# A change to a kernel

A Trainium2 kernel in raw Bass. Each change is traced through the code before it is run; then its result is given, and at the end why.

## The inputs

From the reference program:

~~~python
kernel_name = 'mk_seq_preln_d2_jaxref_r4_c357a1'
~~~

The reference program's inputs, by name, type and shape:

~~~text
L0_attn_x: float32 [4, 1024, 256]
L0_attn_Wp: float32 [256, 256]
L0_attn_bp: float32 [256]
L0_attn_Wq: float32 [256, 256]
L0_attn_bq: float32 [256]
L0_attn_Wk: float32 [256, 256]
L0_attn_bk: float32 [256]
L0_attn_Wv: float32 [256, 256]
L0_attn_bv: float32 [256]
L0_attn_Wo: float32 [256, 256]
L0_attn_bo: float32 [256]
L0_ffn_router_w: float32 [256, 8]
L0_ffn_router_b: float32 [8]
L0_ffn_expert_up: float32 [8, 1024, 256]
L0_ffn_expert_down: float32 [8, 256, 1024]
L1_attn_Wq: float32 [1024, 256]
L1_attn_Wk: float32 [1024, 256]
L1_attn_Wv: float32 [1024, 256]
L1_attn_Wa: float32 [1024, 256]
L1_attn_ba: float32 [1024]
L1_attn_Wb: float32 [16, 256]
L1_attn_bb: float32 [16]
L1_attn_Wg: float32 [16, 256]
L1_attn_bg: float32 [16]
L1_attn_WaR: float32 [1024, 256]
L1_attn_baR: float32 [1024]
L1_attn_Wo: float32 [256, 1024]
L1_attn_ln_w: float32 [256]
L1_attn_ln_b: float32 [256]
L1_ffn_w_gate: float32 [704, 256]
L1_ffn_w_up: float32 [704, 256]
L1_ffn_w_down: float32 [256, 704]
~~~

## The kernel

This version passes the check below. Parts that the changes do not touch are left out, as marked.

~~~python
from contextlib import ExitStack
import numpy as np
import concourse.bass as bass
from concourse import mybir
ALU = mybir.AluOpType
ACT = mybir.ActivationFunctionType
F32 = mybir.dt.float32
BF16 = mybir.dt.bfloat16
U32 = mybir.dt.uint32
AX = mybir.AxisListType.X
P = 128
D = 256
KD = D // P
LN_EPS = 1e-5
class Chain:
    def __init__(self, eng, sem, per_trip=0):
        self.eng, self.sem, self.base, self.per_trip, self.n, self.trip = eng, sem, 0, per_trip, 0, None
# ... lines 18 to 24 left out
    def link(self, ins, apart=False):
        self.n += 1
        ins.then_inc(self.sem, 1)
        at = self.base + self.n
        at = at if self.trip is None else self.trip * self.per_trip + at
        if apart and self.trip is not None:
            wait_apart(self.eng, self.sem, at)
        else:
            self.eng.wait_ge(self.sem, at)
def wait_apart(eng, sem, at):
    eng.wait_ge(sem, at)
    eng.nop(nofuse=True)
class Scope:
    def __init__(self, nc, stack, tag):
        self.nc, self.stack, self.tag = nc, stack, tag
    def sb(self, name, shape, dt=F32):
        return self.stack.enter_context(self.nc.sbuf_tensor(f"{self.tag}_{name}", shape, dt))
    def psum(self, name, cols=512):
        return self.stack.enter_context(self.nc.psum_tensor(f"{self.tag}_{name}", [P, cols], F32))
    def sem(self, name):
        return self.stack.enter_context(self.nc.semaphore(f"{self.tag}_{name}"))
def rows(ap2, n):
    return ap2.partition_broadcast(P)
def local_attention(nc, x_in, consts, w, x_out, B, S, H):
    DH = D // H
# ... lines 50 to 55 left out
    with ExitStack() as stack:
# ... lines 57 to 73 left out
        loaded = m.sem("loaded"); x_loaded = [m.sem(f"x_loaded{i}") for i in range(2)]
        var_ready = m.sem("var_ready"); rstd_ready = m.sem("rstd_ready"); z_ready = m.sem("z_ready")
        zT_psum = m.sem("zT_psum"); zT_ready = m.sem("zT_ready"); xp_psum = m.sem("xp_psum"); xp_ready = m.sem("xp_ready")
        halo_ready = m.sem("halo_ready"); win_ready = m.sem("win_ready"); qkv_psum = m.sem("qkv_psum"); kv_used = m.sem("kv_used")
        kv_copied = m.sem("kv_copied"); dve_chain = m.sem("dve_chain"); xb_ready = m.sem("xb_ready")
        scored = m.sem("scored"); exp_ready = m.sem("exp_ready"); o_ready = m.sem("o_ready"); oT_psum = m.sem("oT_psum")
        oT_ready = m.sem("oT_ready"); proj_psum = m.sem("proj_psum"); y_ready = m.sem("y_ready"); stored = [m.sem(f"stored{i}") for i in range(UN)]
        x2_loaded = [m.sem(f"x2_loaded{i}") for i in range(UN)]
# ... lines 82 to 85 left out
        def _(sp):
# ... lines 87 to 98 left out
            sp.wait_ge(xp_ready, KD * NT * B)
            with sp.Fori(0, TRIPS2) as i:
# ... lines 101 to 103 left out
                for u in range(UN):
                    sp.wait_ge(y_ready, i * UN + u + 1)
                    sp.dma_start(x_out[bass.ds(i * (UN * P) + u * P, P), :], y[:, u, :]).then_inc(stored[u], 16)
            for u in range(UN):
                sp.wait_ge(stored[u], 16 * TRIPS2)
# ... lines 109 to 116 left out
        def _(dve):
            c = Chain(dve, dve_chain)
            dve.wait_ge(loaded, 16 * LOADS)
            with dve.Fori(0, TRIPS) as i:
                c.enter(i, 4)
                for u in range(2):
# ... lines 123 to 125 left out
                    nc.vector.tensor_scalar(ve[:, u, :], mv[:, u, 1:2], LN_EPS, None, ALU.add).then_inc(var_ready, 1)
                    dve.wait_ge(rstd_ready, i * 2 + u + 1)
                    dve.wait_ge(zT_psum, i * 2)
                    nc.vector.tensor_scalar(z[:, u, :], x[:, u, :], mv[:, u, 0:1], rstd[:, u, :], ALU.subtract, ALU.mult).then_inc(z_ready, 1)
                c.leave(TRIPS)
            def attend(i, u):
# ... lines 132 to 138 left out
                nc.vector.tensor_tensor(sc[:], sc[:], mx[:].unsqueeze(1).to_broadcast([P, 3, H]), ALU.subtract).then_inc(scored, 1)
                dve.wait_ge(x2_loaded[u], i * 16 + 16)
                nc.vector.tensor_tensor(xb[:, u, :], x[:, u, :], bo[:], ALU.add).then_inc(xb_ready, 1)
# ... lines 142 to 154 left out
                nc.vector.tensor_tensor(o[:, u, :], osum[:, u, :], bv[:], ALU.add).then_inc(o_ready, 1)
            def result(i, u):
                dve.wait_ge(proj_psum, i * UN + (u + 1))
                dve.wait_ge(stored[u], i * 16)
                nc.vector.tensor_tensor(y[:, u, :], ps_o[u % 2][:, 0:D], xb[:, u, :], ALU.add).then_inc(y_ready, 1)
# ... lines 160 to 165 left out
        def _(act):
            act.wait_ge(loaded, 16 * LOADS)
            with act.Fori(0, B) as b:
                with act.Fori(0, NT // 2) as i:
                    for u in range(2):
                        n = b * NT + i * 2 + u
                        act.wait_ge(zT_psum, n + 1)
                        nc.scalar.copy(zT[:, u], ps_t[u][:, 0:D].rearrange("p (k t) -> p k t", k=KD)).then_inc(zT_ready, 1)
# ... lines 174 to 177 left out
            act.wait_ge(xp_ready, KD * NT * B)
            by_batch = xpT[:].rearrange("p k (b s) -> p k b s", b=B)
            nc.scalar.copy(by_batch[:, :, :, 0:1], by_batch[:, :, :, S:S + 1]).then_inc(halo_ready, 1)
            nc.scalar.copy(by_batch[:, :, :, S + 1:S + 2], by_batch[:, :, :, 1:2]).then_inc(halo_ready, 1)
            act.wait_ge(halo_ready, 2)
            def copy_qkv(t, u):
                act.wait_ge(kv_used, t * UN)
                for j in range(4):
                    act.wait_ge(qkv_psum, t * (4 * UN) + (4 * u + j + 1))
                    dst, src = (qraw[:, u, :], ps_q[:, 0:D]) if j == 0 else (kv[:, u, j - 1, :], ps_kv[j - 1][:])
                    nc.scalar.copy(dst, src).then_inc(kv_copied, 1)
# ... lines 189 to 191 left out
            def copy_oT(t, u):
                act.wait_ge(oT_psum, t * UN + (u + 1))
                nc.scalar.copy(oT[:, u], ps_t[u % 2][:, 0:D].rearrange("p (k t) -> p k t", k=KD)).then_inc(oT_ready, 1)
            with act.Fori(0, B) as b:
                with act.Fori(0, NT // UN) as i:
                    t = b * (NT // UN) + i
                    act.wait_ge(qkv_psum, t * (4 * UN))
                    for u in range(UN):
                        nc.scalar.copy(win[:, u], xpT[:, :, bass.ds(b * SW + i * (UN * P) + u * P, P + 2)]).then_inc(win_ready, 1)
# ... lines 201 to 204 left out
        def _(pe):
# ... lines 206 to 220 left out
            pe.wait_ge(xp_ready, KD * NT * B)
# ... lines 222 to 242 left out
def mixture_of_experts(nc, x_in, consts, w, x_out, T, E, F):
    TT = 512
    ST = TT // P
# ... lines 246 to 248 left out
    with ExitStack() as stack:
# ... lines 250 to 252 left out
        rw = m.sb("rw", [P, KD, E]); rb = m.sb("rb", [P, E])
# ... lines 254 to 262 left out
        loaded = m.sem("loaded"); w_loaded = [m.sem(f"w_loaded{e}") for e in range(E)]
        x_loaded = [m.sem(f"x_loaded{b}") for b in range(2)]; var_ready = m.sem("var_ready"); rstd_ready = m.sem("rstd_ready"); z_ready = m.sem("z_ready")
        zT_psum = m.sem("zT_psum"); zT_ready = m.sem("zT_ready"); logit_psum = m.sem("logit_psum"); shifted = m.sem("shifted")
        exp_ready = m.sem("exp_ready"); chain = m.sem("chain"); up_psum = m.sem("up_psum"); h_ready = m.sem("h_ready")
        down_psum = m.sem("down_psum"); added = m.sem("added"); stored = [m.sem(f"stored{b}") for b in range(2)]
# ... lines 268 to 277 left out
        def _(sp):
# ... lines 279 to 287 left out
            def tile(i, b, trip, last):
                if not last:
                    sp.wait_ge(stored[1 - b], (trip + b) * 16)
                    load_x(i + 1, 1 - b)
                sp.wait_ge(added, (i + 1) * (E * ST))
                sp.dma_start(x_out[bass.ds(i * TT, TT), :].rearrange("(s p) d -> p s d", p=P), acc[:, b]).then_inc(stored[b], 16)
            every_tile(sp, tile)
            for b in range(2):
                sp.wait_ge(stored[b], 16 * (TRIPS // 2))
        @block.gpsimd
        def _(pool):
            pool.wait_ge(loaded, 16 * LOADS)
            with pool.Fori(0, TRIPS) as i:
                pool.wait_ge(var_ready, i + 1)
                nc.gpsimd.tensor_tensor(rstd[:], ve[:], mhalf[:].to_broadcast([P, ST]), ALU.pow).then_inc(rstd_ready, 1)
        @block.vector
        def _(dve):
            c = Chain(dve, chain)
            dve.wait_ge(loaded, 16 * LOADS)
            def norm(i, b, trip):
# ... lines 308 to 314 left out
                nc.vector.tensor_scalar(ve[:], mv[:, :, 1], LN_EPS, None, ALU.add).then_inc(var_ready, 1)
                dve.wait_ge(rstd_ready, i + 1)
                for s in range(ST):
                    nc.vector.tensor_scalar(z[:, s, :], acc[:, b, s, :], mv[:, s, 0:1], rstd[:, s:s + 1], ALU.subtract, ALU.mult).then_inc(z_ready, 1)
            def shift(i):
# ... lines 320 to 323 left out
                nc.vector.tensor_tensor(lm[:], lg[:], sm[:].unsqueeze(2).to_broadcast([P, ST, E]), ALU.subtract).then_inc(shifted, 1)
# ... lines 325 to 338 left out
            def tile(i, b, trip, last):
                for e in range(E):
# ... lines 341 to 347 left out
                    for s in range(ST):
                        dve.wait_ge(down_psum, i * (E * ST) + (e * ST + s + 1))
                        if e > 0:
                            dve.wait_ge(added, i * (E * ST) + ((e - 1) * ST + s + 1))
                        nc.vector.scalar_tensor_tensor(acc[:, b, s, :], ps_dn[s][:, 0:D], comb[:, b, s, e:e + 1], acc[:, b, s, :],
                                                       ALU.mult, ALU.add).then_inc(added, 1)
# ... lines 354 to 364 left out
        def _(act):
            def copy_zT(i, b):
                for k in range(KD):
                    act.wait_ge(zT_psum, i * KD + (k + 1))
                    nc.scalar.copy(zT[:, b, k, :], ps_t[:]).then_inc(zT_ready, 1)
# ... lines 370 to 372 left out
            def tile(i, b, trip, last):
                for e in range(E):
                    if e >= 2:
                        act.wait_ge(down_psum, i * (E * ST) + (e - 1) * ST)
# ... lines 377 to 387 left out
        def _(pe):
# ... lines 389 to 398 left out
            def down_products(i, e):
                pe.wait_ge(h_ready, i * (E * FB) + (e + 1) * FB)
                for s in range(ST):
                    pe.wait_ge(added, i * (E * ST) + max((e - 1) * ST + s + 1, 0))
# ... lines 403 to 406 left out
            def transposes(i):
                pe.wait_ge(shifted, i)
                for k in range(KD):
                    if k > 0:
                        pe.wait_ge(zT_ready, i * KD + k)
                    for s in range(ST):
                        pe.wait_ge(z_ready, i * ST + (s + 1))
                        ins = nc.tensor.transpose(ps_t[:, s * P:(s + 1) * P], z[:, s, k * P:(k + 1) * P], ident[:])
                    ins.then_inc(zT_psum, 1)
            def logits(i, b):
                pe.wait_ge(zT_ready, (i + 1) * KD)
                for s in range(ST):
                    for k in range(KD):
                        ins = nc.tensor.matmul(ps_t[:, s * E:(s + 1) * E], zT[:, b, k, s * P:(s + 1) * P], rw[:, k, :],
                                               start=(k == 0), stop=(k == KD - 1))
                ins.then_inc(logit_psum, 1)
            def tile(i, b, trip, last):
                for e in range(E):
                    if not last and e == TRANSPOSE_AT:
                        transposes(i + 1)
                    elif not last and e == LOGITS_AT:
# ... lines 428 to 435 left out
C = 32
HG = 4
def delta_consts():
    row = np.arange(P)
    b, s = row // C, row % C
    t = np.arange(C)
    same = b[:, None] == b[None, :]
    upto = same & (s[:, None] <= s[None, :])
    first_half = same & (s[:, None] < C // 2)
    cum = -(upto.astype(np.float32) - first_half.astype(np.float32))
    nb = P // C
    ends = np.zeros((P, 2, nb), np.float32)
    for j in range(nb):
        ends[(b == j) & (s < C // 2), 0, j] = -1.0
        ends[(b == j) & (s >= C // 2), 1, j] = -1.0
# ... lines 451 to 455 left out
    return {"cum": cum.astype(np.float32), "ends": ends.reshape(P, 2 * nb), "mask": mask.reshape(P, 4 * C), "eye": eye}
def delta_attention(nc, x_in, consts, w, x_out, B, S, H, DH):
    DI = H * DH
    NHP = H // 2
    NCH = S // C
    NG = H // HG
    GW = HG * DH
    with ExitStack() as stack:
        m = Scope(nc, stack, "da")
        ident = m.sb("ident", [P, P]); mhalf = m.sb("mhalf", [P, 1])
        cum = m.sb("cum", [P, P]); ends = m.sb("ends", [P, 2 * B]); mask = m.sb("mask", [P, 4 * C]); eye = m.sb("eye", [P, C])
        wx = m.sb("wx", [P, KD, 5, DI]); wbg = m.sb("wbg", [P, KD, 2 * H]); wo = m.sb("wo", [P, NHP, D])
        ba = m.sb("ba", [P, 2, DI]); bbg = m.sb("bbg", [P, 2 * H]); lnw = m.sb("lnw", [P, D]); lnb = m.sb("lnb", [P, D])
        x = m.sb("x", [P, D]); z = m.sb("z", [P, D]); xz = m.sb("xz", [P, D]); xn = m.sb("xn", [P, D]); xnT = m.sb("xnT", [P, KD, P])
        st = m.sb("st", [P, 2, 6]); mv = m.sb("mv", [P, 2, 2]); ve = m.sb("ve", [P, 2]); rstd = m.sb("rstd", [P, 2])
        e = m.sb("e", [P, 2, DI])
        sp = m.sb("sp", [P, 2, DI])
        eG = m.sb("eG", [P, 2, DI]); eGn = m.sb("eGn", [P, 2, DI])
        k = m.sb("k", [P, DI]); v = m.sb("v", [P, DI]); q = m.sb("q", [P, DI]); tmp = m.sb("tmp", [P, DI])
        ss = m.sb("ss", [P, H]); ssm = m.sb("ssm", [P, H]); kinv = m.sb("kinv", [P, H])
        bg = m.sb("bg", [P, 2 * H]); bge = m.sb("bge", [P, 2 * H]); sig = m.sb("sig", [P, 2 * H]); nsig = m.sb("nsig", [P, 2 * H])
# ... lines 477 to 486 stand in the diff
                 "krb_ready krm_ready ft_psum ft_act chain act_chain state_scaled decay_ready end_kept cleared gram_psum mask_done gram_ready dbl_psum y_ready w_psum w_ready part_psum "
                 "u_psum u_ready pu_psum wr_ready ds_psum s_updated ur_psum ur_ready o_psum o_ready dr_psum r_updated oT_psum oT_ready "
                 "out_psum out_ready stored xz_ready").split()
        (loaded, x_loaded, var_ready, rstd_ready, z_ready, xn_ready, xT_psum, xT_ready, proj_psum, a_ready, k_ready, sq_ready, ss_ready, kinv_ready,
         e_ready, sp_ready, bg_ready, bge_ready, sig_ready, q_ready, v_ready, g_ready, fac_ready, kb_ready, kprev_ready, km_ready, bv_ready, qp_ready,
         krb_ready, krm_ready, ft_psum, ft_act, chain, act_chain, state_scaled, decay_ready, end_kept, cleared, gram_psum, mask_done, gram_ready, dbl_psum, y_ready, w_psum, w_ready, part_psum,
         u_psum, u_ready, pu_psum, wr_ready, ds_psum, s_updated, ur_psum, ur_ready, o_psum, o_ready, dr_psum, r_updated, oT_psum, oT_ready,
         out_psum, out_ready, stored, xz_ready) = [m.sem(n) for n in names]
        per_head = lambda a: a.rearrange("p (h d) -> p h d", d=DH)
        over_head = lambda a, n=H: a.unsqueeze(2).to_broadcast([P, n, DH])
        LEVELS = 5
        HJ = HG // 2
# ... lines 499 to 504 stand in the diff
        ORDER = (("G", 0), "W0", "V0", ("G", 1), ("D", 0, 0), "U0", ("D", 0, 1), ("D", 1, 0), "W1", "I0", ("D", 1, 1), "S0",
                 ("D", 2, 0), ("D", 2, 1), "U1", ("D", 3, 0), "I1", ("D", 3, 1), "S1", ("D", 4, 0), ("D", 4, 1))
        LN_AT = (2, 8, 14)
        gram_at = lambda i, g, rec: i * (2 * NG) + (2 * g + rec + 1)
        dbl_at = lambda i, g, lvl, rec: i * (10 * NG) + (10 * g + 2 * lvl + rec + 1)
        y_at = lambda i, g, lvl, rec: i * (10 * NG) + (10 * g + 2 * lvl + rec + 1)
        once = lambda i, g: i * NG + (g + 1)
        LOADS = 18
        block = stack.enter_context(nc.Block())
        chunk_rows = lambda a, i, b: a[bass.ds(i * C + b * S, C), :]
        def every_chunk(eng, chunk):
            with eng.Fori(0, NCH - 1) as i:
                chunk(i, False)
            chunk(NCH - 1, True)
        @block.sync
        def _(sp_):
# ... lines 521 to 529 left out
            def load_x(i):
                for b in range(B):
                    sp_.dma_start(x[b * C:(b + 1) * C, :], chunk_rows(x_in, i, b)).then_inc(x_loaded, 16)
            def chunk(i, last):
                if not last:
                    sp_.wait_ge(xz_ready, i + 1)
                    load_x(i + 1)
                sp_.wait_ge(out_ready, i + 1)
                for b in range(B):
                    sp_.dma_start(chunk_rows(x_out, i, b), y[b * C:(b + 1) * C, :]).then_inc(stored, 16)
            load_x(0)
            every_chunk(sp_, chunk)
            sp_.wait_ge(stored, 16 * B * NCH)
        @block.gpsimd
        def _(pool):
# ... lines 545 to 549 left out
            def chunk(i, last):
                pool.wait_ge(z_ready, i + 1)
                pool.wait_ge(out_ready, i)
                nc.gpsimd.tensor_tensor(xz[:], x[:], z[:], ALU.add).then_inc(xz_ready, 1)
                pool.wait_ge(ss_ready, i + 1)
                nc.gpsimd.tensor_tensor(kinv[:], ssm[:], mhalf[:].to_broadcast([P, H]), ALU.pow).then_inc(kinv_ready, 1)
                pool.wait_ge(v_ready, i + 1)
                pool.wait_ge(sig_ready, i * 2 + 2)
                pool.wait_ge(fac_ready, i * 2 + 2)
                nc.gpsimd.tensor_tensor(per_head(bv), per_head(v[:]), over_head(sig[:, 0:H]), ALU.mult).then_inc(bv_ready, 1)
                pool.wait_ge(q_ready, i + 1)
                for rec in range(2):
# ... lines 562 to 573 stand in the diff
                    norms(i + 1)
            norms(0)
            pool.wait_ge(cleared, 1)
            every_chunk(pool, chunk)
# ... lines 578 to 585 stand in the diff
            def gram_mask(i, g, rec):
                lo = 0 if rec == 0 else C
                dve.wait_ge(gram_psum, gram_at(i, g, rec))
                for q_ in range(2):
                    ins = nc.vector.tensor_tensor(gm[:, rec, g % 2, q_, :, lo:3 * C], gram_ps[:, q_, :, lo:3 * C],
                                                  mask[:, lo:3 * C].unsqueeze(1).to_broadcast([P, HJ, 3 * C - lo]), ALU.mult)
                ins.then_inc(mask_done, 1)
                dve.wait_ge(mask_done, gram_at(i, g, rec))
                c.link(nc.vector.transpose(nn[:, rec], gm[:, rec, g % 2, :, :, C:2 * C]))
                nc.vector.tensor_tensor(db[:, rec, 0, :, :, 1, :], nn[:, rec], eye[:].unsqueeze(1).unsqueeze(1).to_broadcast([P, 2, HJ, C]), ALU.add).then_inc(gram_ready, 1)
            def powers(i, g, lvl, rec):
                dve.wait_ge(dbl_psum, dbl_at(i, g, lvl, rec))
                out = power_ps[rec]
                if lvl > 0:
                    last = lvl == LEVELS - 1
                    ins = nc.vector.tensor_tensor(nn[:, rec] if last else db[:, rec, lvl % 2, :, :, 1, :], db[:, rec, (lvl - 1) % 2, :, :, 1, :], out[:, :, :, 1, :], ALU.add)
# ... lines 602 to 607 left out
            def add_bv(i, g):
                dve.wait_ge(w_psum, once(i, g))
                nc.vector.tensor_tensor(W[:, 0], wu_ps[:, :, 0], by_head(bv[:, g * GW:(g + 1) * GW]), ALU.add).then_inc(w_ready, 1)
            def clipped(i, g):
                dve.wait_ge(pu_psum, once(i, g))
                gamma = sig[:, H + g * HG:H + (g + 1) * HG].rearrange("p (j q) -> p q j", q=2).unsqueeze(3).to_broadcast([P, 2, HJ, DH])
                c.link(nc.vector.tensor_tensor(r[:], by_head(v[:, g * GW:(g + 1) * GW]), po_ps[:, :, 0], ALU.subtract))
                c.link(nc.vector.tensor_scalar(r[:], r[:], 1.0, -1.0, ALU.min, ALU.max))
                c.link(nc.vector.tensor_tensor(r[:], r[:], gamma, ALU.mult))
# ... lines 617 to 624 stand in the diff
                    c.link(nc.vector.bn_aggr(mv[:, n], st[:, n]))
                    nc.vector.tensor_scalar(ve[:, n:n + 1], mv[:, n, 1:2], LN_EPS, None, ALU.add).then_inc(var_ready, 1)
                if step == 0:
                    dve.wait_ge(x_loaded, i * (16 * B) + 16 * B)
                    variance(0, x)
                elif step == 1:
                    dve.wait_ge(rstd_ready, i * 2 + 1)
                    dve.wait_ge(xz_ready, i)
                    nc.vector.tensor_scalar(z[:], x[:], mv[:, 0, 0:1], rstd[:, 0:1], ALU.subtract, ALU.mult).then_inc(z_ready, 1)
                    dve.wait_ge(z_ready, i + 1)
                    variance(1, z)
                else:
                    dve.wait_ge(rstd_ready, i * 2 + 2)
                    dve.wait_ge(xT_psum, i)
                    c.link(nc.vector.tensor_scalar(xn[:], z[:], mv[:, 1, 0:1], rstd[:, 1:2], ALU.subtract, ALU.mult))
                    c.link(nc.vector.tensor_tensor(xn[:], xn[:], lnw[:], ALU.mult))
                    nc.vector.tensor_tensor(xn[:], xn[:], lnb[:], ALU.add).then_inc(xn_ready, 1)
            def chunk(i, last):
                for rec in range(2):
                    dve.wait_ge(proj_psum, i * 9 + (rec + 1))
                    nc.vector.tensor_tensor(sp[:, rec], pair[rec][:], ba[:, rec], ALU.add).then_inc(a_ready, 1)
                dve.wait_ge(sq_ready, i + 1)
                c.link(nc.vector.tensor_reduce(ss[:], per_head(tmp[:]), AX, ALU.add))
                nc.vector.tensor_scalar(ssm[:], ss[:], 1e-24, None, ALU.max).then_inc(ss_ready, 1)
                dve.wait_ge(proj_psum, i * 9 + 4)
                nc.vector.tensor_tensor(bg[:], pair[3][:, 256:256 + 2 * H], bbg[:], ALU.add).then_inc(bg_ready, 1)
                dve.wait_ge(bge_ready, i + 1)
                c.link(nc.vector.tensor_scalar(bge[:], bge[:], 1.0, None, ALU.add))
                nc.vector.reciprocal(sig[:], bge[:]).then_inc(sig_ready, 1)
                dve.wait_ge(sig_ready, i * 2 + 1)
                nc.vector.tensor_scalar(nsig[:], sig[:], -1.0, None, ALU.mult).then_inc(sig_ready, 1)
                dve.wait_ge(proj_psum, i * 9 + 5)
                dve.wait_ge(ft_psum, i * 7)
                nc.vector.tensor_copy(q[:], pair[0][:]).then_inc(q_ready, 1)
                dve.wait_ge(proj_psum, i * 9 + 6)
                nc.vector.tensor_copy(v[:], pair[1][:]).then_inc(v_ready, 1)
                dve.wait_ge(kinv_ready, i + 1)
                dve.wait_ge(sig_ready, i * 2 + 2)
                c.link(nc.vector.tensor_tensor(per_head(k[:]), per_head(k[:]), over_head(kinv[:]), ALU.mult))
                for rec in range(2):
                    dve.wait_ge(g_ready, i * 4 + 2 * rec + 1)
                    c.link(nc.vector.tensor_tensor(tmp[:], eG[:, rec], k[:], ALU.mult))
                    nc.vector.tensor_tensor(per_head(Kb[:, rec]), per_head(tmp[:]), over_head(nsig[:, rec * H:(rec + 1) * H]), ALU.mult).then_inc(kb_ready, 1)
                    if rec == 0:
                        c.link(nc.vector.scalar_tensor_tensor(Kprev, e[:, 0], 1.0, tmp[:], ALU.add, ALU.mult))
                    dve.wait_ge(g_ready, i * 4 + 2 * rec + 2)
                    nc.vector.tensor_tensor(Km[:, rec], eGn[:, rec], k[:], ALU.mult).then_inc(km_ready, 1)
                for slot in range(NG + 1):
                    g, s = slot, slot - 1
                    for at, what in enumerate(ORDER):
                        if slot == 2 and not last and at in LN_AT:
                            layer_norms(i + 1, LN_AT.index(at))
                        if what[0] in "GD":
                            if g >= NG:
                                continue
                            if what[0] == "G":
                                gram_mask(i, g, what[1])
                            else:
                                powers(i, g, what[1], what[2])
                        elif s >= 0:
                            if what == "W0":
                                if s == 0:
                                    dve.wait_ge(bv_ready, i + 1)
                                add_bv(i, s)
                            elif what == "I0":
                                clipped(i, s)
                            elif what[0] == "S":
                                update(i, s, int(what[1]))
                dve.wait_ge(out_psum, i + 1)
                dve.wait_ge(stored, i * (16 * B))
                nc.vector.tensor_tensor(y[:], pair[1][:, 0:D], xz[:], ALU.add).then_inc(out_ready, 1)
            for step in range(3):
                layer_norms(0, step)
            with dve.Fori(0, NCH - 1) as i:
                c.enter(i, 40)
                chunk(i, False)
                c.leave(NCH - 1)
            chunk(NCH - 1, True)
        @block.scalar
# ... lines 704 to 712 stand in the diff
            def chunk(i, last):
                act.wait_ge(proj_psum, i * 9 + 3)
                nc.scalar.copy(k[:], pair[2][:]).then_inc(k_ready, 1)
                nc.scalar.activation(tmp[:], pair[2][:], ACT.Square).then_inc(sq_ready, 1)
                act.wait_ge(bg_ready, i + 1)
                nc.scalar.activation(bge[:], bg[:], ACT.Exp, scale=-1.0).then_inc(bge_ready, 1)
                for rec in range(2):
                    act.wait_ge(a_ready, i * 2 + (rec + 1))
                    nc.scalar.activation(e[:, rec], sp[:, rec], ACT.Exp, scale=-1.0).then_inc(e_ready, 1)
# ... lines 722 to 724 left out
                for rec in range(2):
                    act.wait_ge(proj_psum, i * 9 + (7 + rec))
                    nc.scalar.activation(eG[:, rec], pair[2 + rec][:], ACT.Exp).then_inc(g_ready, 1)
                    nc.scalar.activation(eGn[:, rec], pair[2 + rec][:], ACT.Exp, scale=-1.0).then_inc(g_ready, 1)
                act.wait_ge(proj_psum, i * 9 + 9)
                for rec in range(2):
                    nc.scalar.activation(fac[:, rec].rearrange("p a b c -> p (a b c)"), pair[0][:, rec * 512:rec * 512 + NHP * 2 * B], ACT.Exp).then_inc(fac_ready, 1)
                for n, dst in ((0, FS[:, :, 1, :]), (1, FS[:, :, 0, :]), (2, FK[:, 0]), (3, FS[:, :, 2, :]), (4, FR[:, :, 0, :]), (5, FK[:, 1]), (6, FR[:, :, 1, :])):
                    act.wait_ge(ft_psum, i * 7 + (n + 1))
                    nc.scalar.copy(dst, pair[n % 4][:].rearrange("p (h t) -> p h t", t=P)).then_inc(ft_act, 1)
                for s in range(NG):
                    copy_u(i, s, 0)
                    copy_u(i, s, 1)
                    act.wait_ge(o_psum, once(i, s))
                    nc.scalar.copy(by_head(o[:, s * GW:(s + 1) * GW]), po_ps[:, :, 1]).then_inc(o_ready, 1)
                act.wait_ge(oT_psum, i + 1)
                nc.scalar.copy(oT, pair[0][:].rearrange("p (h t) -> p h t", t=P)).then_inc(oT_ready, 1)
# ... lines 742 to 747 left out
        def _(pe):
            mm = nc.tensor.matmul
            apart = lambda sem, at: wait_apart(pe, sem, at)
            heads = [(b, q_, j) for j in range(HJ) for q_ in range(2) for b in range(B)]
            rows_of = lambda b: slice(b * C, (b + 1) * C)
            feat = lambda q_: slice(DH * q_, DH * (q_ + 1))
            def gram(i, g, rec):
                F = (FS, FR)[rec]
                lo = 0 if rec == 0 else 1
                for b, q_, j in heads:
                    f, hp, rw = feat(q_), g * HJ + j, rows_of(b)
                    ins = mm(gram_ps[rw, q_, j, lo * C:3 * C], FK[f, rec, hp, rw], F[f, hp, lo - rec:3 - rec, rw], start=True, stop=True)
                ins.then_inc(gram_psum, 1)
            def double(i, g, lvl, rec):
                if lvl == 0:
                    apart(gram_ready, gram_at(i, g, rec))
                    apart(y_ready, i * (10 * NG) + 10 * g)
                else:
                    apart(y_ready, y_at(i, g, lvl - 1, rec))
                for b, q_, j in heads:
                    rw = rows_of(b)
                    out = power_ps[rec][rw, q_, j]
                    if lvl == 0:
                        ins = mm(out[:, 0, :], gm[rw, rec, g % 2, q_, j, C:2 * C], nn[rw, rec, q_, j], start=True, stop=True)
                    else:
                        lo = 1 if lvl == LEVELS - 1 else 0
                        ins = mm(out[:, lo:2, :], dbT[rw, rec, q_, j], db[rw, rec, (lvl - 1) % 2, q_, j, lo:2, :], start=True, stop=True)
                ins.then_inc(dbl_psum, 1)
            def state_w(i, g, rec):
                if rec == 0:
                    apart(ur_ready, i * NG + g)
                else:
                    apart(u_ready, once(i, g))
# ... lines 781 to 798 stand in the diff
                for b, q_, j in heads:
                    rw = rows_of(b)
                    ins = mm(wu_ps[rw, q_, 2 + rec, j], TT[rw, rec, g % 2, q_, j], W[rw, rec, q_, j], start=True, stop=True)
                ins.then_inc((u_psum, ur_psum)[rec], 1)
            def inner_parts(i, g, rec):
                apart((u_ready, ur_ready)[rec], once(i, g))
                for b, q_, j in heads:
# ... lines 806 to 820 stand in the diff
                    for kk in range(KD):
                        ins = mm(out[:, half * 512:(half + 1) * 512], xnT[:, kk, :], wx[:, kk, j, half * 512:(half + 1) * 512], start=(kk == 0), stop=(kk == KD - 1))
                ins.then_inc(proj_psum, 1)
            def transpose_x(i):
                pe.wait_ge(xn_ready, i + 1)
                for kk in range(KD):
                    ins = nc.tensor.transpose(pair[3][:, kk * P:(kk + 1) * P], xn[:, kk * P:(kk + 1) * P], ident[:])
                ins.then_inc(xT_psum, 1)
            def chunk(i, last):
                pe.wait_ge(xT_ready, i + 1)
                project(pair[0], 0, 0)
                pe.wait_ge(out_ready, i)
                project(pair[1], 1, 0)
                project(pair[2], 2, 0)
                for kk in range(KD):
                    ins = mm(pair[3][:, 256:256 + 2 * H], xnT[:, kk, :], wbg[:, kk, :], start=(kk == 0), stop=(kk == KD - 1))
                ins.then_inc(proj_psum, 1)
                pe.wait_ge(a_ready, i * 2 + 1)
                project(pair[0], 3, 0)
                pe.wait_ge(a_ready, i * 2 + 2)
                project(pair[1], 4, 0)
                pe.wait_ge(sq_ready, i + 1)
                pe.wait_ge(bg_ready, i + 1)
                for rec in range(2):
                    pe.wait_ge(sp_ready, i * 2 + (rec + 1))
                    for half in range(2):
                        ins = mm(pair[2 + rec][:, half * 512:(half + 1) * 512], cum[:], sp[:, rec, half * 512:(half + 1) * 512], start=True, stop=True)
                    ins.then_inc(proj_psum, 1)
                pe.wait_ge(q_ready, i + 1)
                for rec in range(2):
                    for hp in range(NHP):
                        ins = mm(pair[0][:, rec * 512 + hp * 2 * B:rec * 512 + (hp + 1) * 2 * B], sp[:, rec, hp * P:(hp + 1) * P], ends[:], start=True, stop=True)
                ins.then_inc(proj_psum, 1)
                for n, (src, ready) in enumerate((
                        (Kb[:, 0], [(kb_ready, i * 2 + 1), (fac_ready, i * 2 + 2)]), (Kprev, [(km_ready, i * 2 + 1), (v_ready, i + 1)]),
                        (Km[:, 0], [(km_ready, i * 2 + 1), (g_ready, i * 4 + 2)]), (Qp[0], [(qp_ready, i * 2 + 1), (g_ready, i * 4 + 4)]),
                        (Kb[:, 1], [(kb_ready, i * 2 + 2), (ft_act, i * 7 + 1)]), (Km[:, 1], [(km_ready, i * 2 + 2), (ft_act, i * 7 + 2)]),
                        (Qp[1], [(qp_ready, i * 2 + 2), (ft_act, i * 7 + 3)]))):
                    for sem, at in ready:
                        pe.wait_ge(sem, at)
                    for hp in range(NHP):
                        ins = nc.tensor.transpose(pair[n % 4][:, hp * P:(hp + 1) * P], src[:, hp * P:(hp + 1) * P], ident[:])
                    ins.then_inc(ft_psum, 1)
                pe.wait_ge(ft_act, i * 7 + 7)
                for slot in range(NG + 1):
                    g, s = slot, slot - 1
                    if slot == 1:
                        apart(state_scaled, i * 2 + 2)
                    for what in ORDER:
                        if what[0] in "GD":
                            if g >= NG:
                                continue
                            if what[0] == "D":
                                double(i, g, what[1], what[2])
                                continue
                            apart(*((r_updated, i * NG + max(s, 0)) if what[1] == 0 else (mask_done, gram_at(i, g, 0))))
                            gram(i, g, what[1])
                        elif s >= 0:
                            rec = int(what[1])
                            if what[0] == "S" and rec == 0:
                                apart(mask_done, gram_at(i, min(g, NG - 1), 1))
                            {"W": state_w, "V": state_parts, "U": solve, "I": inner_parts, "S": state_update}[what[0]](i, s, rec)
                pe.wait_ge(r_updated, (i + 1) * NG)
                pe.wait_ge(o_ready, (i + 1) * NG)
                for hp in range(NHP):
                    ins = nc.tensor.transpose(pair[0][:, hp * P:(hp + 1) * P], o[:, hp * P:(hp + 1) * P], ident[:])
                ins.then_inc(oT_psum, 1)
                if not last:
                    transpose_x(i + 1)
                pe.wait_ge(oT_ready, i + 1)
                for hp in range(NHP):
                    ins = mm(pair[1][:, 0:D], oT[:, hp, :], wo[:, hp, :], start=(hp == 0), stop=(hp == NHP - 1))
                ins.then_inc(out_psum, 1)
            pe.wait_ge(loaded, 16 * LOADS)
# ... lines 895 to 898 left out
def fp4_feed_forward(nc, x_in, consts, w, x_out, T, I):
    IC = -(-I // P)
    HI = I // 2
    NT = T // P
    UN = 4
    TRIPS = NT // UN
    with ExitStack() as stack:
        m = Scope(nc, stack, "ff")
        ident = m.sb("ident", [P, P]); mhalf = m.sb("mhalf", [P, 1])
        guT = [m.sb(f"guT{j}", [P, KD, I]) for j in range(2)]
# ... lines 909 to 911 left out
        raw = m.sb("raw", [P, UN, I]); mag = m.sb("mag", [P, UN, I]); sgn = m.sb("sgn", [P, UN, I])
        ratio = m.sb("ratio", [P, I]); level = m.sb("level", [P, I]); above = m.sb("above", [P, I]); qz = m.sb("qz", [P, UN, D]); qh = m.sb("qh", [P, UN, I])
        amax = m.sb("amax", [P, I // FP4_BLOCK]); scl = m.sb("scl", [P, I // FP4_BLOCK]); inv = m.sb("inv", [P, I // FP4_BLOCK])
        silu = m.sb("silu", [P, UN, I]); hqT = m.sb("hqT", [P, UN, IC, P])
        ps_z = m.psum("ps_z"); ps_h = [m.psum(f"ps_h{i}") for i in range(2)]
        ps_g = [m.psum(f"ps_g{i}") for i in range(2)]; ps_u = [m.psum(f"ps_u{i}") for i in range(2)]; ps_y = m.psum("ps_y")
        loaded = m.sem("loaded"); w_loaded = [m.sem(f"w_loaded{i}") for i in range(2)]; w_signs = m.sem("w_signs"); w_quantised = m.sem("w_quantised")
        wT_psum = m.sem("wT_psum"); wT_ready = m.sem("wT_ready"); chain = m.sem("chain")
        x_loaded = [m.sem(f"x_loaded{i}") for i in range(UN)]; var_ready = m.sem("var_ready"); rstd_ready = m.sem("rstd_ready")
        z_ready = m.sem("z_ready"); z_signs = m.sem("z_signs"); qz_ready = m.sem("qz_ready"); zT_psum = m.sem("zT_psum")
        zT_ready = m.sem("zT_ready"); gu_psum = m.sem("gu_psum"); silu_ready = m.sem("silu_ready"); h_ready = m.sem("h_ready")
        h_signs = m.sem("h_signs"); qh_ready = m.sem("qh_ready"); hT_psum = m.sem("hT_psum"); hT_ready = m.sem("hT_ready")
        y_psum = m.sem("y_psum"); y_ready = m.sem("y_ready"); stored = [m.sem(f"stored{i}") for i in range(UN)]
        items = []
        for j, name in enumerate(("w_gate", "w_up")):
            for r in range(IC):
                n = min(P, I - r * P)
                items.append((w[name][r * P:r * P + n, :], n, D, [guT[j][:, k, r * P:r * P + n] for k in range(KD)]))
        for r in range(KD):
            items.append((w["w_down"][r * P:(r + 1) * P, :], P, I,
                          [downT[0:min(P, I - k * P), k, r * P:(r + 1) * P] for k in range(IC)]))
        block = stack.enter_context(nc.Block())
        @block.sync
        def _(sp):
# ... lines 936 to 943 left out
            def store_y(i, u):
                sp.wait_ge(y_ready, i * UN + (u + 1))
                sp.dma_start(x_out[bass.ds(i * (UN * P) + u * P, P), :], y[:, u, :]).then_inc(stored[u], 16)
# ... lines 947 to 954 left out
            for u in range(UN):
                sp.wait_ge(stored[u], 16 * TRIPS)
# ... lines 957 to 964 left out
        def _(dve):
            c = Chain(dve, chain)
            def fp4(n, cols, magnitude, sign, out, done):
                nb = cols // FP4_BLOCK
                blocks = lambda a: a.rearrange("p (b e) -> p b e", e=FP4_BLOCK)
                per_block = lambda a: a[0:n, 0:nb].unsqueeze(2).to_broadcast([n, nb, FP4_BLOCK])
                r, l, a = ratio[0:n, 0:cols], level[0:n, 0:cols], above[0:n, 0:cols]
                c.link(nc.vector.tensor_reduce(amax[0:n, 0:nb], blocks(magnitude), AX, ALU.max))
                c.link(nc.vector.tensor_scalar(scl[0:n, 0:nb], amax[0:n, 0:nb], 1.0 / FP4_MAX, 1e-12, ALU.mult, ALU.max))
                c.link(nc.vector.reciprocal(inv[0:n, 0:nb], scl[0:n, 0:nb]))
                c.link(nc.vector.tensor_tensor(blocks(r), blocks(magnitude), per_block(inv), ALU.mult))
                nc.vector.tensor_scalar(a, r, 0.25, None, ALU.is_gt)
                c.link(nc.vector.tensor_scalar(l, r, 5.0, 2.0, ALU.is_gt, ALU.mult))
                for at in (3.5, 2.5):
                    c.link(nc.vector.scalar_tensor_tensor(l, r, at, l, ALU.is_gt, ALU.add))
# ... lines 980 to 983 left out
                nc.vector.tensor_tensor(out, l, sign, ALU.mult).then_inc(done, 1)
# ... lines 985 to 990 left out
            def norm(i):
# ... lines 992 to 998 left out
                for u in range(UN):
                    nc.vector.tensor_scalar(ve[:, u, :], mv[:, u, 1:2], LN_EPS, None, ALU.add).then_inc(var_ready, 1)
                for u in range(UN):
                    dve.wait_ge(rstd_ready, i * UN + (u + 1))
                    nc.vector.tensor_scalar(z[:, u, :], x[:, u, :], mv[:, u, 0:1], rstd[:, u, :], ALU.subtract, ALU.mult).then_inc(z_ready, 1)
# ... lines 1004 to 1006 left out
            def hidden(i, u):
                dve.wait_ge(silu_ready, i * UN + (u + 1))
                for j in range(2):
                    nc.vector.tensor_tensor(raw[:, u, j * HI:(j + 1) * HI], silu[:, u, j * HI:(j + 1) * HI], ps_u[j][:, 0:HI], ALU.mult).then_inc(h_ready, 1)
# ... lines 1011 to 1013 left out
            def result(i, u):
                dve.wait_ge(y_psum, i * UN + (u + 1))
                dve.wait_ge(stored[u], i * 16)
                nc.vector.tensor_tensor(y[:, u, :], ps_y[:, 0:D], x[:, u, :], ALU.add).then_inc(y_ready, 1)
# ... lines 1018 to 1025 left out
        def _(act):
# ... lines 1027 to 1040 left out
            def copy_zT(i, u):
                act.wait_ge(zT_psum, i * UN + (u + 1))
                nc.scalar.copy(zqT[:, u], ps_z[:, 0:D].rearrange("p (k t) -> p k t", k=KD)).then_inc(zT_ready, 1)
# ... lines 1044 to 1052 left out
            def copy_hT(i, u):
# ... lines 1054 to 1056 left out
                nc.scalar.copy(hqT[0:I - 5 * P, u, 5, :], ps_h[1][0:I - 5 * P, P:2 * P]).then_inc(hT_ready, 1)
# ... lines 1058 to 1108 left out
_OUT = (4, 1024, 256)
def build(nc, a, out):
    B, S, _ = _OUT
    T = B * S
# ... lines 1113 to 1140 left out
    for name, array in arrays.items():
# ... lines 1142 to 1147 left out
~~~

## The check

Each version is built for the chip and then run in the instruction-level simulator with its race detector on. The run must end, and the outputs must be finite and agree with the reference within bounds. A version can fail by a data race, a semaphore race, a deadlock, NaN or inf, wrong values, a read of memory that it has not written, or a refusal by the build. The simulator fills memory that was never written with NaN and refuses most reads of bytes that still belong to an earlier tile.

## Change 1, to the kernel above

~~~diff
--- before.py
+++ after.py
@@ -477,10 +477,10 @@
         Kb = m.sb("Kb", [P, 2, DI]); Km = m.sb("Km", [P, 2, DI]); Qp0 = m.sb("Qp0", [P, DI])
         Kprev, Qp, bv, o, oT = e[:, 0], (Qp0, q), sp[:, 1], eG[:, 0], eG[:, 1].rearrange("p (h t) -> p h t", t=P)
         FS = m.sb("FS", [P, NHP, 3, P]); FR = m.sb("FR", [P, NHP, 2, P]); FK = m.sb("FK", [P, 2, NHP, P])
-        M = m.sb("M", [P, 2, NHP, B, DH])
-        fac = m.sb("fac", [P, 2, NHP, 2, B]); prev_end = m.sb("prev_end", [P, 2, NHP, B]); decay = m.sb("decay", [P, 2, NHP, B])
+        M = m.sb("M", [P, 2, NG, B, HG // 2, DH])
+        fac = m.sb("fac", [P, 2, NHP, 2, B]); prev_end = m.sb("prev_end", [P, 2, NHP, B]); decay = m.sb("decay", [P, 2, NG, B, HG // 2])
         gm = m.sb("gm", [P, 2, 2, 2, HG // 2, 4 * C]); db = m.sb("db", [P, 2, 2, 2, HG // 2, 2, C]); dbT = m.sb("dbT", [P, 2, 2, HG // 2, C]); nn = m.sb("nn", [P, 2, 2, HG // 2, C]); TT = m.sb("TT", [P, 2, 2, 2, HG // 2, C])
-        W = m.sb("W", [P, 2, 2, HG // 2, DH]); U = m.sb("U", [P, 2, 2, HG // 2, B, DH]); r = m.sb("r", [P, 2, HG // 2, DH]); y = m.sb("y", [P, D])
+        W = m.sb("W", [P, 2, 2, HG // 2, DH]); U = m.sb("U", [P, 2, 2, HG // 2, DH]); r = m.sb("r", [P, 2, HG // 2, DH]); y = m.sb("y", [P, D])
         pair = [m.psum(f"pair{i}", 1024) for i in range(4)]
         names = ("loaded x_loaded var_ready rstd_ready z_ready xn_ready xT_psum xT_ready proj_psum a_ready k_ready sq_ready ss_ready kinv_ready "
                  "e_ready sp_ready bg_ready bge_ready sig_ready q_ready v_ready g_ready fac_ready kb_ready kprev_ready km_ready bv_ready qp_ready "
@@ -499,6 +499,7 @@
         JW = HJ * DH
         gram_ps = pair[0][:].rearrange("p (q c) -> p q c", q=2)[:, :, 0:HJ * 4 * C].rearrange("p q (j c) -> p q j c", j=HJ)
         power_ps = [pair[1][:, rec * 512:rec * 512 + HG * 2 * C].rearrange("p (q j s c) -> p q j s c", q=2, j=HJ, s=2) for rec in range(2)]
+        update_ps = pair[0][:].rearrange("p (h r c) -> p h r c", h=2, r=2)
         wu_ps = pair[2][:].rearrange("p (q k j e) -> p q k j e", q=2, k=4, j=HJ)
         po_ps = pair[3][:].rearrange("p (q k j e) -> p q k j e", q=2, k=4, j=HJ)
         by_head = lambda a: a.rearrange("p (j q e) -> p q j e", q=2, e=DH)
@@ -562,12 +563,13 @@
                     pool.wait_ge(g_ready, i * 4 + 2 * rec + 1)
                     pool.wait_ge(qp_ready, i * 2 + rec)
                     nc.gpsimd.tensor_tensor(Qp[rec][:], q[:], eG[:, rec], ALU.mult).then_inc(qp_ready, 1)
-                nc.gpsimd.tensor_tensor(decay[:], fac[:, :, :, 0, :], prev_end[:], ALU.mult).then_inc(decay_ready, 1)
+                nc.gpsimd.tensor_tensor(decay[:].rearrange("p r g b j -> p (r g) j b"), fac[:, :, :, 0, :].rearrange("p r (g j) b -> p (r g) j b", j=HJ),
+                                        prev_end[:].rearrange("p r (g j) b -> p (r g) j b", j=HJ), ALU.mult).then_inc(decay_ready, 1)
                 pool.wait_ge(decay_ready, i + 1)
                 pool.wait_ge(r_updated, i * NG)
                 for rec in range(2):
-                    st_ = M[:, rec].rearrange("p a b c -> p (a b) c")
-                    nc.gpsimd.tensor_tensor(st_, st_, decay[:, rec].rearrange("p a b -> p (a b)").unsqueeze(2).to_broadcast([P, NHP * B, DH]), ALU.mult).then_inc(state_scaled, 1)
+                    st_ = M[:, rec].rearrange("p g b j e -> p (g b j) e")
+                    nc.gpsimd.tensor_tensor(st_, st_, decay[:, rec].rearrange("p g b j -> p (g b j)").unsqueeze(2).to_broadcast([P, NHP * B, DH]), ALU.mult).then_inc(state_scaled, 1)
                 nc.gpsimd.tensor_copy(prev_end[:], fac[:, :, :, 1, :]).then_inc(end_kept, 1)
                 pool.wait_ge(end_kept, i + 1)
                 if not last:
@@ -578,8 +580,7 @@
         @block.vector
         def _(dve):
             c = Chain(dve, chain)
-            c.link(nc.vector.memset(M[:].rearrange("p a b c d -> p (a b c d)"), 0.0))
-            c.link(nc.vector.memset(U[:].rearrange("p a b c d e -> p (a b c d e)"), 0.0))
+            c.link(nc.vector.memset(M[:].rearrange("p r g b j e -> p (r g b j e)"), 0.0))
             nc.vector.memset(prev_end[:].rearrange("p a b c -> p (a b c)"), 1.0).then_inc(cleared, 1)
             dve.wait_ge(loaded, 16 * LOADS)
             flat = lambda a: a.rearrange("p q j c -> p (q j c)")
@@ -617,8 +618,8 @@
                 nc.vector.tensor_tensor(W[:, 1], wu_ps[:, :, 1], r[:], ALU.add).then_inc(wr_ready, 1)
             def update(i, g, rec):
                 dve.wait_ge((ds_psum, dr_psum)[rec], once(i, g))
-                st_ = M[:, rec, 2 * g:2 * g + 2].rearrange("p a b c -> p (a b c)")
-                nc.vector.tensor_tensor(st_, pair[0][:, rec * 512:(rec + 1) * 512], st_, ALU.add).then_inc((s_updated, r_updated)[rec], 1)
+                st_ = M[:, rec, g].rearrange("p (h b) j e -> p h (b j e)", h=2)
+                nc.vector.tensor_tensor(st_, update_ps[:, :, rec, :], st_, ALU.add).then_inc((s_updated, r_updated)[rec], 1)
             def layer_norms(i, step):
                 def variance(n, src):
                     c.link(nc.vector.bn_stats(st[:, n], src[:]), apart=True)
@@ -704,9 +705,7 @@
         def _(act):
             def copy_u(i, g, rec):
                 act.wait_ge((u_psum, ur_psum)[rec], once(i, g))
-                for b in range(B):
-                    ins = nc.scalar.copy(U[b * C:(b + 1) * C, rec, :, :, b, :], wu_ps[b * C:(b + 1) * C, :, 2 + rec])
-                ins.then_inc((u_ready, ur_ready)[rec], 1)
+                nc.scalar.copy(U[:, rec], wu_ps[:, :, 2 + rec]).then_inc((u_ready, ur_ready)[rec], 1)
             def copy_xT(i):
                 act.wait_ge(xT_psum, i + 1)
                 nc.scalar.copy(xnT[:], pair[3][:, 0:D].rearrange("p (k t) -> p k t", k=KD)).then_inc(xT_ready, 1)
@@ -781,18 +780,18 @@
                 F = (FS, FR)[rec]
                 for b, q_, j in heads:
                     f, hp, rw = feat(q_), g * HJ + j, rows_of(b)
-                    ins = mm(wu_ps[rw, q_, rec, j], F[f, hp, 1 - rec, rw], M[f, rec, hp, b, :], start=True, stop=True)
+                    ins = mm(wu_ps[rw, q_, rec, j], F[f, hp, 1 - rec, rw], M[f, rec, g, b, j, :], start=True, stop=True)
                 if rec == 0:
                     ins.then_inc(w_psum, 1)
             def state_parts(i, g, rec):
                 apart(o_ready, i * NG + g)
                 for b, q_, j in heads:
                     f, hp, rw = feat(q_), g * HJ + j, rows_of(b)
-                    mm(po_ps[rw, q_, 0, j], FS[f, hp, 0, rw], M[f, 0, hp, b, :], start=(j == 0), stop=False, skip_group_check=True)
+                    mm(po_ps[rw, q_, 0, j], FS[f, hp, 0, rw], M[f, 0, g, b, j, :], start=(j == 0), stop=False, skip_group_check=True)
                 for b, q_, j in heads:
                     f, hp, rw = feat(q_), g * HJ + j, rows_of(b)
-                    mm(po_ps[rw, q_, 1, j], FS[f, hp, 2, rw], M[f, 0, hp, b, :], start=False, stop=False, skip_group_check=True)
-                    mm(po_ps[rw, q_, 1, j], FR[f, hp, 1, rw], M[f, 1, hp, b, :], start=False, stop=False, skip_group_check=True)
+                    mm(po_ps[rw, q_, 1, j], FS[f, hp, 2, rw], M[f, 0, g, b, j, :], start=False, stop=False, skip_group_check=True)
+                    mm(po_ps[rw, q_, 1, j], FR[f, hp, 1, rw], M[f, 1, g, b, j, :], start=False, stop=False, skip_group_check=True)
             def solve(i, g, rec):
                 apart((w_ready, wr_ready)[rec], once(i, g))
                 apart(y_ready, y_at(i, g, LEVELS - 1, rec))
@@ -806,15 +805,19 @@
                     rw = rows_of(b)
                     G = gm[rw, rec, g % 2, q_, j]
                     if rec == 0:
-                        mm(po_ps[rw, q_, 0, j], G[:, 0:C], U[rw, 0, q_, j, b], start=False, stop=True, skip_group_check=True)
-                    ins = mm(po_ps[rw, q_, 1, j], G[:, 2 * C:3 * C], U[rw, rec, q_, j, b], start=False, stop=(rec == 1), skip_group_check=True)
+                        mm(po_ps[rw, q_, 0, j], G[:, 0:C], U[rw, 0, q_, j], start=False, stop=True, skip_group_check=True)
+                    ins = mm(po_ps[rw, q_, 1, j], G[:, 2 * C:3 * C], U[rw, rec, q_, j], start=False, stop=(rec == 1), skip_group_check=True)
                 ins.then_inc((pu_psum, o_psum)[rec], 1)
             def state_update(i, g, rec):
-                for q_ in range(2):
+                if rec == 1:
+                    apart(s_updated, once(i, g))
+                for b in (0, 2, 1, 3):
+                    rw = rows_of(b)
                     for j in range(HJ):
-                        col = (g * HG + 2 * j + q_) * DH
-                        ins = mm(pair[0][feat(q_), rec * 512 + j * B * DH:rec * 512 + (j + 1) * B * DH], Km[:, rec, col:col + DH],
-                                 U[:, rec, q_, j].rearrange("p b e -> p (b e)"), start=True, stop=True)
+                        for q_ in range(2):
+                            col = (g * HG + 2 * j + q_) * DH
+                            at = (b % 2) * JW + j * DH
+                            ins = mm(update_ps[feat(q_), b // 2, rec, at:at + DH], Km[rw, rec, col:col + DH], U[rw, rec, q_, j], start=True, stop=True)
                 ins.then_inc((ds_psum, dr_psum)[rec], 1)
             def project(out, j, n0):
                 for half in range(2):
~~~

### Trace

1. Hunks in order.
   - M becomes [P,2,NG,B,HJ,DH], decay [P,2,NG,B,HJ], and U loses its B axis.
   - `update_ps` is a new view of `pair[0]`, "p (h r c)".
   - Pool decay product and M scaling use the new axis order.
   - DVE drops the memset of U and its chain link.
   - DVE `update` reads `update_ps[:, :, rec, :]` and M[:, rec, g].
   - ACT `copy_u` makes one copy in place of B copies.
   - PE `state_w` and `state_parts` index M as [g, b, j]; `inner_parts` drops b from U.
   - `state_update` waits on `s_updated` for rec 1, then issues 16 matmuls with 32 contraction rows over b in (0,2,1,3).

2. Sizes. C=32 and B=4 fill 128 rows. The 1024-column `pair` tiles and `feat` slices give DH=64, DI=1024, H=16, NHP=8, NG=4, HJ=2, JW=128. M is 2·8·4·64 elements before and 2·4·4·2·64 after, the same count. U shrinks, so space is no issue.

3. Decay views. fac[:, :, :, 0, :] has strides r=64, hp=8, b=1. Splitting hp into (g j) gives g=16, j=8, and r=64=4·16, so (r g) merges. For prev_end, r=32, g=8, j=4, b=1, and it merges. For decay, r=32, g=8, b=2, j=1; viewed as (r g) j b it merges with r=4·8. All three are [P,8,2,4], three free dimensions, like the `by_head` operands. The stored value is fac[r, 2g+j, 0, b]·prev_end[r, 2g+j, b], matching hp = g*HJ+j. Pool touches SBUF only.

4. Scaling of M. M[:, rec] as (g b j) e is 32×64, and decay[:, rec] as (g b j) is 32 = NHP*B. The orders agree. Its waits on `decay_ready` and `r_updated` stay. `state_parts` and `state_w` use M[f, rec, g, b, j], a contiguous 64-element run for the same head.

5. Does anything still need zeros in U? The old product contracted all 128 rows and relied on a block-diagonal U. The new one contracts Km[rw] with U[rw], 32 rows of one batch, and `inner_parts` also reads U[rw]. `nc.scalar.copy(U[:, rec], wu_ps[:, :, 2 + rec])` writes every partition, q, j, e before `u_ready`/`ur_ready`. The source was filled over all four `rows_of(b)` by `solve`. Both sides are [P,2,2,64]. No unwritten byte is read.

6. Chain count. One link left the prologue, outside `c.enter(i, 40)`. The links inside the loop are unchanged, so 40 per trip stands. `enter` is among the left-out lines, but `base` and `n` are run-time counts rather than a literal for the prologue. `cleared` still follows the linked M memset.

7. Output addressing. `update_ps` has h stride 512 floats, which is one bank, r stride 256, c=256. Batch b writes h=b//2, c=(b%2)·128+j·64+e. b=0: bank 0, 0..127. b=1: bank 0, 128..255. b=2 and 3: bank 1 likewise. DVE views M[:, rec, g] as h, (b j e), giving the same (b%2)·128+j·64+e. Both are [P,2,256], with one PSUM input for the DVE instruction. Each matmul output is 64 columns inside one bank on partitions 64q..64q+63, so 16 matmuls cover all 128 partitions × 512 columns. The head column (g*4+2j+q)*64 is as before.

8. has_written. Every update matmul is `start=True, stop=True` with no later accumulating matmul on its bytes, so clearing the bank's bits loses no partial sum. The open groups of `po_ps` are in `pair[3]`, untouched.

9. Do both recs now sharing both banks give a PE/DVE collision? For group s, S0 writes both banks and DVE `update(.,.,0)` reads both. S1 then waits `apart(s_updated, once(i, g))`, called with g=s: for i=0, s=0 the value is 1; for s=3 it is 4. DVE has read rec 0 before the S1 writes. S0 itself follows `apart(mask_done, gram_at(i, min(g, NG - 1), 1))`, so the gram masks have left the banks.

10. After S1, the next writer of `pair[0]` in slots up to 3 is G0, waiting `r_updated` ≥ i·4+s. At slot 2, s=1: group 0 updated. At slot 3: groups 0 and 1. That is each S1 already issued.

11. Slot 4 skips G. Can S0 of group 3 write while DVE still reads rec 1 of group 2? This is newly the same pair of banks. PE does U0 first, with `apart((w_ready, wr_ready)[rec], once(i, g))` at i·4+4. That increment is on `add_bv(i, 3)`, queued on DVE after `update(i, 2, 1)`. The Trainium skill's PSUM page gives VectorE a strict FIFO queue, and the vector page has an instruction wait for the pipe to empty, except for unheld ones that start earlier. `add_bv` is also later by a full streamed read, so its completion follows the earlier read. The old bank-0 reuse was covered by this same edge too.

12. Deadlock from the new wait? S1 on PE needs DVE's S0 update. Ahead of that on DVE lie G0, W0, G1, D00, D01, D10, I0 and D11, whose PE producers all precede S0 in ORDER. `ds_psum` is raised before PE reaches S1. In slot 2 the `layer_norms(i+1)` steps need `xT_psum` ≥ i+1, raised by PE at the start of chunk i or earlier, and `rstd_ready`/`xz_ready` from Pool, which waits on nothing in S1. `x_loaded` for i+1 follows `xz_ready`. At step 0 in slot 2 Pool's scaling is already required by slot 1. No cycle.

13. WAR on U. `copy_u` for group s+1 waits `u_psum` raised by U0(s+1), later than S0(s) and S1(s) in PE order; matmuls complete in program order. DVE's `update` writes M[., rec, g] only after `ds_psum`/`dr_psum`, later than W and V reading it.

14. Row tiles within one `state_update`. Contraction starts are 0, 64, 32, 96, all legal. b=0 and b=1 write bank 0 on the same quadrants from different row tiles, with no semaphore between. The Trainium skill's PSUM page says concurrent writes of this kind raise a collision. With order 0,2,1,3, b=0 issues (j0q0),(j0q1),(j1q0),(j1q1), then b=2 issues four into bank 1, then b=1. In-order starts matter: b=2's j1q1 reuses the array tile of b=2's j0q1, so it starts a full stream after it, and b=2's j0q1 started no earlier than b=0's j1q1. So b=1's first matmul starts at least one stream length after b=0's last, and equal-length matmuls have then ended. The same holds for b=2 against b=3 with b=1 between. The timing separates them, though no explicit wait does. A checker demanding a semaphore would object.

15. Weighing. Layouts, the zero removal, the counts and the cross-engine bank reuse close. The riskiest access is b=1 writing bank 0 after b=0; the line that separates them is `for b in (0, 2, 1, 3):` with `update_ps[feat(q_), b // 2, rec, ...]`. The forecast is a pass, with a bank conflict there as the remaining danger.

Verdict before the run: it passes the check (chance of passing: 69 in 100).

### Result

The version failed with a data race.

~~~text
PsumBankConflict: PSUM bank conflict (core 0): PE WRITE(da_pair0) and the earlier PE WRITE(da_pair0) both use PSUM bank 0, partitions 0-31, and nothing orders them: the earlier instruction is PE instruction #4295 and engine PE is only synchronized with PE instructions through #4212. PSUM collision: two Tensor Engine matmuls from different row tiles (stationary operands at SBUF partitions 0 and 32, tiling mode 32x64) write the same PSUM bank quadrant (partitions 0-63 and 0-63) without ordering. The PE array runs different row tiles of one tiling mode concurrently; on trn2 this is NRT error 1004 (PSUM_COLLISION) at 4 or more fp32 columns per matmul and silently wrong sums at 1-2 columns.
Prior Instruction I-7111 :  PE Matmult out=[dt.float32@da_pair0_set+64:[[1024, 64], [1, 64]]] in=[dt.float32@da_U_set+64:[[512, 32], [1, 64]], dt.float32@da_Km_set+128:[[2048, 32], [1, 64]]] start_tensor_calc=True stop_tensor_calc=True tile_size=(32, 64) tile_position=(0, 0) 
Current Instruction I-7117 :  PE Matmult out=[dt.float32@da_pair0_set+128:[[1024, 64], [1, 64]]] in=[dt.float32@da_U_set+16384:[[512, 32], [1, 64]], dt.float32@da_Km_set+65536:[[2048, 32], [1, 64]]] start_tensor_calc=True stop_tensor_calc=True tile_size=(32, 64) tile_position=(32, 0) 
~~~

## Trying a fix

Step 14 already names this pair: I-7111 is batch 0 (stationary partition 0), I-7117 batch 1 (partition 32), both in bank 0 of `da_pair0`; its timing is no ordering. PE must wait for the batch 0 and 2 matmuls before batches 1 and 3, as all eight banks are taken.

~~~diff
--- before.py
+++ after.py
@@ -487,10 +487,10 @@
                  "krb_ready krm_ready ft_psum ft_act chain act_chain state_scaled decay_ready end_kept cleared gram_psum mask_done gram_ready dbl_psum y_ready w_psum w_ready part_psum "
                  "u_psum u_ready pu_psum wr_ready ds_psum s_updated ur_psum ur_ready o_psum o_ready dr_psum r_updated oT_psum oT_ready "
-                 "out_psum out_ready stored xz_ready").split()
+                 "out_psum out_ready stored xz_ready half_psum").split()
         (loaded, x_loaded, var_ready, rstd_ready, z_ready, xn_ready, xT_psum, xT_ready, proj_psum, a_ready, k_ready, sq_ready, ss_ready, kinv_ready,
          e_ready, sp_ready, bg_ready, bge_ready, sig_ready, q_ready, v_ready, g_ready, fac_ready, kb_ready, kprev_ready, km_ready, bv_ready, qp_ready,
          krb_ready, krm_ready, ft_psum, ft_act, chain, act_chain, state_scaled, decay_ready, end_kept, cleared, gram_psum, mask_done, gram_ready, dbl_psum, y_ready, w_psum, w_ready, part_psum,
          u_psum, u_ready, pu_psum, wr_ready, ds_psum, s_updated, ur_psum, ur_ready, o_psum, o_ready, dr_psum, r_updated, oT_psum, oT_ready,
-         out_psum, out_ready, stored, xz_ready) = [m.sem(n) for n in names]
+         out_psum, out_ready, stored, xz_ready, half_psum) = [m.sem(n) for n in names]
         per_head = lambda a: a.rearrange("p (h d) -> p h d", d=DH)
         over_head = lambda a, n=H: a.unsqueeze(2).to_broadcast([P, n, DH])
@@ -813,4 +813,7 @@
                     apart(s_updated, once(i, g))
                 for b in (0, 2, 1, 3):
+                    if b == 1:
+                        ins.then_inc(half_psum, 1)
+                        apart(half_psum, gram_at(i, g, rec))
                     rw = rows_of(b)
                     for j in range(HJ):
~~~

The last batch 2 matmul raises `half_psum`, and matmuls complete in order, so batches 1 and 3 start with both banks quiet. `state_update` runs S0 then S1 for each group, so its count is 2·NG per chunk and equals `gram_at(i, g, rec)`. The producer is issued before the wait, so no deadlock arises. One more semaphore is needed. The main risk is a hidden fault in DVE's reads of the two shared banks, chiefly in slot 4, where only `w_ready` orders them. Chance of passing: 88 in 100.

The patched version passed the check.

The run confirms that the added wait satisfies the race detector and that the `gram_at` count ends without deadlock; the patched version was not run on a chip. The patch cures the fault and keeps all of the change, giving up any overlap between batches 0 and 2 and batches 1 and 3. The forecast's "only `w_ready` orders them" cannot be checked in full: `solve` also waits on `y_ready`, whose increments stand in left-out lines, so the printed code does not show whether that wait orders them too.

## Why change 1 failed

The deciding rule is in the message and on the Trainium skill's PSUM page: different row tiles of one tiling mode that write one bank × quadrant need software synchronisation. Before the change each `state_update` matmul contracted all 128 rows, so there was one row tile and queue order was enough. On a chip it is a real hazard (1004 at 4 or more columns; here 64). Whether this spacing actually overlaps was not run.

The trace in hindsight. Step 14 found the exact pair and bank, cited the rule, then closed it with "The timing separates them, though no explicit wait does". It assumed that b=1's first matmul, starting one stream length after b=0's last, finds that matmul ended. A matmul also has a drain beyond its streaming, and the Trainium skill's Tensor page gives in-order starts and ends, which does not put an end before the next start. The stated check includes a race detector, and step 14 even noted that a checker demanding a semaphore would object. The rule should have decided the forecast.

Step 11 closes partly on a looser timing argument as well ("later by a full streamed read"). The edge it names, `w_ready` raised by `add_bv` after `update`, is real, and the patched version passed without any change there. The `s_updated` counts and the `update_ps` offsets recount correctly. The total of 40 links cannot be recounted, because part of `powers` is left out, but the change touches no link inside the loop. Step 6 calls `base` and `n` run-time counts. `n` is Python state that `link` increments while the kernel is built, and the patched version passed with the chain as it was.

To carry over. When a change narrows matmul contractions to row slices, list for each pair of different row tiles the PSUM bank and output quadrants. If the two share one tiling mode, a bank and at least one quadrant, require a wait or an explicit drain between them; issue order or intervening matmuls do not count as one.
